# A change to a kernel

A Trainium2 kernel in raw Bass. Each change is traced through the code before it is run; then its result is given, and at the end why.

## The inputs

From the reference program:

~~~python
kernel_name = 'mk_adaln_ffn_d1_seqx_r2_156cc9'
~~~

The reference program's inputs, by name, type and shape:

~~~text
x: float32 [8, 512, 1024]
cond_1: float32 [8, 1]
L0_cond_Wq: float32 [1024, 1024]
L0_cond_Wk: float32 [1024, 1024]
L0_cond_Wv: float32 [1024, 1024]
L0_cond_Wo: float32 [1024, 1024]
L0_ffn_weight: float32 [1024, 1024]
L0_ffn_bias: float32 [1024]
~~~

## The kernel

This version passes the check below. Parts that the changes do not touch are left out, as marked.

~~~python
import concourse.bass as bass
from concourse import mybir
from contextlib import ExitStack
F32 = mybir.dt.float32
F32R = mybir.dt.float32r
BF16 = mybir.dt.bfloat16
ALU = mybir.AluOpType
ACT = mybir.ActivationFunctionType
AX = mybir.AxisListType
P = 128
B, S, D = 8, 512, 1024
DH = 64
KT = D // P
HG = 4
NG = D // DH // HG
EG = HG * DH
NBLK = HG // 2
QT = S // P
UNITS = HG * QT
STEPS = NG * B
MASKED = -3.0e38
EPS = 1e-5
MAGIC = 12582912.0
TILES = B * S // P
def due(value):
    return not isinstance(value, int) or value > 0
def apart(eng, passed):
    eng.sem_inc(passed, 1)
def adaln_ffn_kernel(nc, x, xT, cond, wq, wk, wv, wo, wf, bias, out):
    oT = nc.dram_tensor("oT_scratch", (KT, P, B, S), F32, kind="Internal").ap()
    wf_scr = nc.dram_tensor("wf_scratch", (P, KT, D), BF16, kind="Internal").ap()
    v_scr = nc.dram_tensor("v_scratch", (B, QT, P, D), F32, kind="Internal").ap()
    x_scr = nc.dram_tensor("x_scratch", (B, 7, P, 2, 2, KT // 2 * P), F32, kind="Internal").ap()
    with ExitStack() as ctx:
        def sb(name, shape, dt, scope=ctx):
            return scope.enter_context(nc.sbuf_tensor(name, shape, dt))
        def sem(name):
            return ctx.enter_context(nc.semaphore(name))
        identb = sb("identb", [P, P], BF16)
        one = sb("one", [P, 1], F32)
        stats = sb("stats", [P, 8], F32)
        wf_sums = sb("wf_sums", [P, KT], F32)
# ... lines 43 to 51 left out
        HALF = D // 2
        CH = KT // 2
# ... lines 54 to 61 left out
        WS = 7 * 2 * CH * P
        XS = 7 * 2 * 2 * CH * P
# ... lines 64 to 91 left out
        qk_tmp = [sb(f"qk_{n}", [P, S // 2], F32, one_ctx) for n in "aur"]
        v_raw = sb("v_raw", [P, QT, HG, DH], F32, one_ctx)
        v_st = sb("v_st", [P, QT, HG, 2 * DH], F32R, one_ctx)
        q_st = sb("q_st", [P, HG, S], F32R, one_ctx)
        k_st = sb("k_st", [P, HG, S], F32R, one_ctx)
        k_sw = sb("k_sw", [P, HG, S], F32R, one_ctx)
        PT_KEYS = 3 * P
        PT = 3 * PT_KEYS + S
        pt_all = sb("pt_all", [P, 4 * PT], F32R, one_ctx)
        pt_hi, pt_lo = [0, PT], [2 * PT, 3 * PT]
        prob = [sb(f"prob{i}", [P, (i + 1) * P], F32, one_ctx)[:, :] for i in range(QT)]
        o_sum = [sb(f"o_sum{i}", [P, S], F32, one_ctx) for i in range(NBLK)]
        one_ctx.close()
        yt_q = sb("yt_q", [P, 2, KT, P], BF16)
        x_tile = sb("x_tile", [P, 2, D], F32)
        x_bias = sb("x_bias", [P, 2, D], F32)
        res = sb("res", [P, 2, D], F32)
        bias_bc = sb("bias_bc", [P, D], F32)
        proj_ps = [ctx.enter_context(nc.psum_tensor(f"proj_ps{i}", [P, S], F32)) for i in range(2)]
        s_ps = [ctx.enter_context(nc.psum_tensor(f"s_ps{i}", [P, S], F32)) for i in range(2)]
        wf_totals = s_ps[0][:, S - KT:S]
        t_ps = [ctx.enter_context(nc.psum_tensor(f"t_ps{i}", [P, S], F32)) for i in range(2)]
        o_ps = [ctx.enter_context(nc.psum_tensor(f"o_ps{i}", [P, S], F32)) for i in range(2)]
        const_ready = sem("const_ready")
        cond_in = sem("cond_in")
        scale_ready = sem("scale_ready")
        qk_in = sem("qk_in")
        qk_sum_done = sem("qk_sum_done")
        qk_hi_done = sem("qk_hi_done")
        qk_lo_done = sem("qk_lo_done")
        x_in = [sem(f"x_in{c}") for c in range(7)]
        product_done = sem("product_done")
        copy_done = sem("copy_done")
        add_done = sem("add_done")
        proj_hi_done = sem("proj_hi_done")
        proj_lo_done = sem("proj_lo_done")
        k_swapped = [sem(f"k_swapped{i}") for i in range(NBLK)]
        v_in = sem("v_in")
        v_hi_done = sem("v_hi_done")
        v_lo_done = sem("v_lo_done")
        s_done = sem("s_done")
        max_may_start = sem("max_may_start")
        max_done = sem("max_done")
        exp_done = sem("exp_done")
        inv_done = sem("inv_done")
        norm_done = sem("norm_done")
        t_done = sem("t_done")
        pt_hi_done = sem("pt_hi_done")
        pt_lo_done = sem("pt_lo_done")
        pv_done = sem("pv_done")
        o_low_done = sem("o_low_done")
        o_sum_done = [sem(f"o_sum_done{i}") for i in range(2)]
        o_out = [sem(f"o_out{i}") for i in range(NBLK)]
        A11, S4, A12, S2, S1, S3, A22 = range(7)
        ORDER = [A11, A12, S2, S1, S3, S4, A22]
        PLACE_OF = {c: m for m, c in enumerate(ORDER)}
        M_P1, M_P2, M_P6, M_P5, M_P7, M_P3, M_P4 = range(7)
        ON_OTHER = (M_P2, M_P5, M_P3)
        K, Q = 0, 1
        EVAC = {(K, 0): 2, (Q, 0): 4, (K, 1): 6, (Q, 1): 8}
        NEV = 8
        def qk_bank(w, m):
            return proj_ps[(m in ON_OTHER) ^ (w == Q)][:, 0:S // 2]
        def project(pe, it, g, w, m, half):
            c = ORDER[m]
            j4, j3 = 8 * it + 4 * w, 6 * it + 3 * w
            if half == 0:
                if m == M_P1 and due(j3):
                    pe.wait_ge(add_done, j3)
                if m == M_P2 and due(j4):
                    pe.wait_ge(copy_done, j4)
                if m == M_P6:
# ... lines 164 to 184 left out
        def sum_view(w, blk, half):
            return qk_sum[w][:, blk, :].rearrange("p (t j s) -> p t j s", j=2, s=P)[:, :, half, :]
        def bank_view(w, m):
            return qk_bank(w, m).rearrange("p (t s) -> p t s", s=P)
        COPY_P1, COPY_U, COPY_P5, COPY_C21 = range(4)
        ADD_C11, ADD_C22, ADD_C12 = range(3)
        def qk_copy(act, it, w, which):
            m = (M_P1, M_P6, M_P5, M_P4)[which]
            act.wait_ge(product_done, 14 * it + 7 * w + m + 1)
            if which == COPY_C21:
                if due(count := (it - 1) * NEV + EVAC[w, 1]):
                    act.wait_ge(proj_lo_done, count)
                act.activation(sum_view(w, 1, 0), bank_view(w, m), ACT.Copy).then_inc(copy_done, 1)
            else:
                add = (ADD_C11, ADD_C12, ADD_C22)[which]
                if due(count := 6 * it + 3 * w - 2 + add):
                    act.wait_ge(add_done, count)
                act.activation(qk_tmp[which][:, :], qk_bank(w, m), ACT.Copy).then_inc(copy_done, 1)
        def qk_add(dve, it, w, which):
            m, copy, blk, half = ((M_P2, COPY_P1, 0, 0), (M_P7, COPY_P5, 1, 1), (M_P3, COPY_U, 0, 1))[which]
            dve.wait_ge(product_done, 14 * it + 7 * w + m + 1)
            dve.wait_ge(copy_done, 8 * it + 4 * w + copy + 1)
            if due(count := (it - 1) * NEV + EVAC[w, blk]):
                dve.wait_ge(proj_lo_done, count)
            dve.tensor_tensor(sum_view(w, blk, half), bank_view(w, m),
                              qk_tmp[copy][:, :].rearrange("p (t s) -> p t s", s=P), ALU.add).then_inc(add_done, 1)
        def halves(blk):
            return [(2 * blk, slice(0, DH), slice(DH, P)), (2 * blk + 1, slice(DH, P), slice(0, DH))]
        def evac_hi(act, it, w, blk):
            act.wait_ge(add_done, 6 * it + 3 * w + (3 if blk == 0 else 2))
            if blk == 1:
                act.wait_ge(copy_done, 8 * it + 4 * w + 4)
            if due(count := (it - 1) * UNITS + (blk + 1) * 2 * QT):
                act.wait_ge(s_done, count)
            if w == Q:
                act.wait_ge(scale_ready, it + 1)
            else:
                if due(count := it * 32):
                    act.wait_ge(k_swapped[blk], count)
            for head, src, _ in halves(blk):
                if w == Q:
                    act.activation(q_st[src, head, :], qk_sum[w][src, blk, :], ACT.Copy,
                                   scale=q_scale[src, 0:1]).then_inc(proj_hi_done, 1)
                else:
                    act.activation(k_st[src, head, :], qk_sum[w][src, blk, :], ACT.Copy).then_inc(proj_hi_done, 1)
        def evac_lo(dve, it, w, blk):
            for i, (head, src, dst) in enumerate(halves(blk)):
                dve.wait_ge(proj_hi_done, it * NEV + EVAC[w, blk] - 1 + i)
                if w == Q:
                    dve.scalar_tensor_tensor(out=q_st[dst, head, :], in0=qk_sum[w][src, blk, :],
                                             scalar=q_scale[src, 0:1], in1=q_st[src, head, :].bitcast(F32),
                                             op0=ALU.mult, op1=ALU.subtract).then_inc(proj_lo_done, 1)
                else:
                    dve.tensor_tensor(k_st[dst, head, :], qk_sum[w][src, blk, :], k_st[src, head, :].bitcast(F32),
                                      ALU.subtract).then_inc(proj_lo_done, 1)
        def swap_k(sp, it, blk):
            sp.wait_ge(proj_lo_done, it * NEV + EVAC[K, blk])
            heads = slice(2 * blk, 2 * blk + 2)
            sp.dma_start(k_sw[0:DH, heads, :].bitcast(F32), k_st[DH:P, heads, :].bitcast(F32)).then_inc(k_swapped[blk], 16)
            sp.dma_start(k_sw[DH:P, heads, :].bitcast(F32), k_st[0:DH, heads, :].bitcast(F32)).then_inc(k_swapped[blk], 16)
        def scores(pe, it, u):
            h, qt = divmod(u, QT)
            n = it * UNITS + u
            if u % (2 * QT) == 0:
                pe.wait_ge(k_swapped[h // 2], (it + 1) * 32)
                pe.wait_ge(proj_lo_done, it * NEV + EVAC[Q, h // 2])
            if due(count := n - 1):
                pe.wait_ge(max_done, count)
            w = (qt + 1) * P
            q = q_st[:, h, qt * P:(qt + 1) * P]
            pe.matmul(s_ps[u % 2][:, 0:w], q, k_sw[:, h, 0:w], start=True, stop=False)
            pe.matmul(s_ps[u % 2][:, 0:w], q, k_st[:, h, 0:w], start=False, stop=True).then_inc(s_done, 1)
        def mask_max(dve, it, u):
            qt = u % QT
            n = it * UNITS + u
            w = (qt + 1) * P
            dve.wait_ge(s_done, n + 1)
            if due(count := n - 3):
                dve.wait_ge(t_done, count)
            apart(dve, max_may_start)
            dve.tensor_tensor_reduce(prob[u % QT], s_ps[u % 2][:, 0:w], mask[:, S - w:S], 1.0,
                                     -MASKED, ALU.add, ALU.min, row_min[:, u % 4:u % 4 + 1]).then_inc(max_done, 1)
        def exponent(act, it, u):
            n = it * UNITS + u
            act.wait_ge(max_done, n + 1)
            act.activation(prob[u % QT], prob[u % QT], ACT.Exp, bias=row_min[:, u % 4:u % 4 + 1],
                           scale=-1.0, accum_out=row_sum[:, u % 4:u % 4 + 1]).then_inc(exp_done, 1)
        def invert(dve, it, u):
            n = it * UNITS + u
            dve.wait_ge(exp_done, n + 1)
            dve.reciprocal(row_inv[:, u % 4:u % 4 + 1], row_sum[:, u % 4:u % 4 + 1]).then_inc(inv_done, 1)
        def normalise(pool, it, u):
            w = (u % QT + 1) * P
            n = it * UNITS + u
            pool.wait_ge(inv_done, n + 1)
            pool.tensor_tensor(prob[u % QT], prob[u % QT],
                               row_inv[:, u % 4:u % 4 + 1].broadcast_to([P, w]), ALU.mult).then_inc(norm_done, 1)
        def transpose(pe, it, u):
            qt = u % QT
            n = it * UNITS + u
            pe.wait_ge(norm_done, n + 1)
            if due(count := n - 1):
                pe.wait_ge(pt_lo_done, count)
            for kb in range(qt + 1):
                mm = pe.transpose(t_ps[u % 2][:, kb * P:(kb + 1) * P], prob[u % QT][:, kb * P:(kb + 1) * P],
                                  ident[:, :])
            mm.then_inc(t_done, 1)
        def pt_view(at, qt):
            first = min(qt * P, 2 * P) if qt == QT - 1 else 0
            at = at + qt * P - first
            return pt_all[:, at:at + (qt + 1) * PT_KEYS].rearrange("p (k q) -> p k q", q=PT_KEYS)[:, :, first:first + P]
        def pt_high(act, it, u):
            h, qt = divmod(u, QT)
            n = it * UNITS + u
            act.wait_ge(t_done, n + 1)
            if qt == 0:
                if due(count := it * HG + h - 1):
                    act.wait_ge(pv_done, count)
            act.activation(pt_view(pt_hi[h % 2], qt), t_ps[u % 2][:, 0:(qt + 1) * P]
                           .rearrange("p (k q) -> p k q", q=P), ACT.Copy).then_inc(pt_hi_done, 1)
        def pt_low(dve, it, u):
            h, qt = divmod(u, QT)
            n = it * UNITS + u
            dve.wait_ge(pt_hi_done, n + 1)
            dve.tensor_tensor(pt_view(pt_lo[h % 2], qt), t_ps[u % 2][:, 0:(qt + 1) * P]
                              .rearrange("p (k q) -> p k q", q=P), pt_view(pt_hi[h % 2], qt).bitcast(F32),
                              ALU.subtract).then_inc(pt_lo_done, 1)
        def times_v(pe, it, h):
            pe.wait_ge(pt_lo_done, it * UNITS + (h + 1) * QT)
            pe.wait_ge(v_lo_done, it * HG + h + 1)
            pe.wait_ge(o_sum_done[h % 2], it * NBLK + h // 2 + 1)
            for kb in range(QT):
                q0 = kb * P
                v = v_st[:, kb, h, :]
                for part in (pt_lo, pt_hi):
                    at = part[h % 2] + kb * PT_KEYS
                    mm = pe.matmul(o_ps[h % 2][:, q0:S], v, pt_all[:, at + q0:at + S],
                                   start=(kb == 0 and part is pt_lo), stop=(kb == QT - 1 and part is pt_hi))
            mm.then_inc(pv_done, 1)
        def o_lower(act, it, h):
            n = it * HG + h
            dst = slice(0, DH) if h % 2 == 0 else slice(DH, P)
            act.wait_ge(pv_done, n + 1)
            act.wait_ge(o_out[h // 2], it * 16 + 1)
            act.activation(o_sum[h // 2][dst, :], o_ps[h % 2][DH:P, :], ACT.Copy).then_inc(o_low_done, 1)
        def o_add(dve, it, h):
            n = it * HG + h
            dst = slice(0, DH) if h % 2 == 0 else slice(DH, P)
            dve.wait_ge(o_low_done, n + 1)
            dve.tensor_tensor(o_sum[h // 2][dst, :], o_ps[h % 2][0:DH, :], o_sum[h // 2][dst, :],
                              ALU.add).then_inc(o_sum_done[h % 2], 1)
        def store_o(sp, it, g, b, blk):
            for parity in range(2):
                sp.wait_ge(o_sum_done[parity], it * NBLK + blk + 2)
            row = g * NBLK + blk
            sp.dma_start(oT[bass.ds(row, 1), :, bass.ds(b, 1), :].rearrange("a p b s -> p (a b s)"), o_sum[blk][:, :]).then_inc(o_out[blk], 16)
        def load_xq(sp, it, b, m):
            c = ORDER[m]
            if isinstance(it, int) and it == 0:
                sp.wait_ge(v_product_done, V_LAST + (3, 3, 4, 4, 5, 5, 6)[c])
            else:
                sp.wait_ge(product_done, (it - 1) * 14 + 7 + m + 1)
            sp.dma_start(xq[:, c, :, :, :, :].rearrange("p j a k s -> p (j a k s)").bitcast(F32),
                         x_scr[bass.ds(b, 1), c, :, :, :, :].rearrange("b p j a f -> p (b j a f)"))\
              .then_inc(x_in[c], 16)
        def batch_scale(dve, it, b):
            if isinstance(it, int) and it == 0:
                dve.wait_ge(cond_in, 16)
            else:
                dve.wait_ge(proj_lo_done, it * NEV)
            dve.tensor_scalar(q_scale[:, 0:1], cond_bc[:, bass.ds(b, 1)], 4.0, -float(DH) ** -0.5,
                              ALU.min, ALU.mult).then_inc(scale_ready, 1)
        def load_v(sp, it, g, b):
            if due(count := it * HG):
                sp.wait_ge(v_lo_done, count)
            sp.dma_start(v_raw[:, :, :, :].rearrange("p t h d -> p t (h d)"),
                         v_scr[bass.ds(b, 1), :, :, g * EG:(g + 1) * EG].rearrange("a t p d -> p (a t) d"))\
              .then_inc(v_in, 16)
        def split_v(pool, it, h):
            hi, lo = v_st[:, :, h, 0:DH], v_st[:, :, h, DH:2 * DH]
            pool.wait_ge(v_in, (it + 1) * 16)
            if due(count := (it - 1) * HG + h + 1):
                pool.wait_ge(pv_done, count)
            pool.tensor_tensor(hi, v_raw[:, :, h, :], one[:, 0:1].rearrange("p (a b) -> p a b", b=1)
                               .broadcast_to([P, QT, DH]), ALU.mult).then_inc(v_hi_done, 1)
            pool.wait_ge(v_hi_done, it * HG + h + 1)
            pool.tensor_tensor(lo, v_raw[:, :, h, :], hi.bitcast(F32), ALU.subtract).then_inc(v_lo_done, 1)
        def w_quad(i, j):
            return w_raw[:, j * CH:(j + 1) * CH, i * P:(i + 1) * P]
        def load_w(sp, n):
            if n >= 1:
                sp.wait_ge(qk_lo_done, 7 * n)
            sp.dma_start(w_raw, (wk, wq)[n % 2][n // 2, :, :, :]).then_inc(qk_in, 16)
# ... lines 378 to 393 left out
        K_SPLITS = {4: (0,), 8: (1,), 10: (2,), 12: (3, 4), 13: (5, 6)}
        Q_SPLITS = {5: (0,), 7: (1,), 8: (2,), 9: (3,), 10: (4,), 12: (5,), 13: (6,)}
        Q_SPLITS_FIRST = {1: (0,), 2: (1,), 4: (2,), 6: (3,), 7: (4,), 8: (5,), 9: (6,)}
        def split_parts(eng, unit, qk_for, late_for, low):
            if qk_for is not None:
                for m in K_SPLITS.get(unit, ()):
                    split_w(eng, 2 * qk_for, m, low)
            if late_for is not None:
                for m in (Q_SPLITS if late_for else Q_SPLITS_FIRST).get(unit, ()):
                    split_w(eng, 2 * late_for + 1, m, low)
        def split_w(eng, n, m, low):
            c, w, g = ORDER[m], n % 2, n // 2
            src = {A11: w_quad(0, 0), A12: w_quad(0, 1), A22: w_quad(1, 1),
# ... lines 407 to 411 left out
            else:
# ... lines 413 to 420 left out
                else:
                    eng.wait_ge(v_product_done, V_LAST + 7)
                eng.activation(wc[w][:, c, 0, :, :], src, ACT.Copy).then_inc(qk_hi_done, 1)
        y_ps = [proj_ps, s_ps]
        yt_ps = t_ps[0][:, :].bitcast(BF16)
# ... lines 426 to 451 left out
        WO_ORDER = ORDER + [KT - 1]
        WO_LOW = ["DVE", "DVE", "POOL", "DVE", "POOL", "DVE", "POOL", "DVE"]
        def load_wo(sp, i):
            k = WO_ORDER[i]
            sp.wait_ge(product_done, (STEPS - 1) * 14 + 7 + min(i, 6) + 1)
            sp.dma_start(wo_raw[:, k, :], wo[:, k, :]).then_inc(wo_in[k], 16)
        def wo_high(act, i):
            k = WO_ORDER[i]
            act.wait_ge(wo_in[k], 16)
            act.activation(wo_hi[k], wo_raw[:, k, :], ACT.Copy).then_inc(wo_hi_done, 1)
        def wo_low(eng, name, i):
            if WO_LOW[i] != name:
                return
            k = WO_ORDER[i]
            eng.wait_ge(wo_hi_done, i + 1)
            eng.tensor_tensor(wo_lo[k], wo_raw[:, k, :], wo_hi[k].bitcast(F32), ALU.subtract)\
               .then_inc(wo_lo_done[name], 1)
        def load_o(sp, t, p):
            if isinstance(t, int) and t < 2:
                sp.wait_ge(product_done, (STEPS - 1) * 14 + 7)
            else:
                if due(count := t - 1):
                    sp.wait_ge(o_lo_done, count)
            sp.dma_start(o_raw[p].rearrange("p (k s) -> p k s", s=P),
                         oT.rearrange("k p b s -> p k (b s)")[:, :, bass.ds(t * P, P)]).then_inc(o_in[p], 16)
        def o_high(eng, t, p):
            if due(count := (t - p) * 8 + 16):
                eng.wait_ge(o_in[p], count)
            if isinstance(t, int) and t < 2:
                eng.activation(o_hi[p], o_raw[p], ACT.Copy).then_inc(o_hi_done, 1)
            else:
                if due(count := 2 * t - 2):
                    eng.wait_ge(y_done, count)
                eng.tensor_tensor(o_hi[p], o_raw[p], one[:, 0:1].broadcast_to([P, D]), ALU.mult)\
                   .then_inc(o_hi_done, 1)
        def o_low_part(eng, t, p):
            eng.wait_ge(o_hi_done, t + 1)
            eng.tensor_tensor(o_lo[p], o_raw[p], o_hi[p].bitcast(F32), ALU.subtract).then_inc(o_lo_done, 1)
        def split_o(pool, t, p):
            o_high(pool, t, p)
            o_low_part(pool, t, p)
# ... lines 493 to 515 left out
        def attention_out_half(pe, t, p, half):
            for k in range(KT):
                attention_out(pe, t, p, half, k)
# ... lines 519 to 548 left out
        def transpose_y(pe, t, p):
            pe.wait_ge(yq_done, t + 1)
            if isinstance(t, int) and t == 0:
                pe.wait_ge(pt_lo_done, STEPS * UNITS)
            else:
                if due(count := t):
                    pe.wait_ge(ytq_done, count)
            for k in range(KT):
                mm = pe.transpose(yt_ps[:, k * P:(k + 1) * P], y_q[p][:, k * P:(k + 1) * P], identb[:, :])
            mm.then_inc(yt_done, 1)
        def evac_yt(act, t, p):
            act.wait_ge(yt_done, t + 1)
            if due(count := t - 1):
                act.wait_ge(f_done, count)
            act.activation(yt_q[:, p, :, :].rearrange("p k q -> p (k q)"), yt_ps, ACT.Copy)\
               .then_inc(ytq_done, 1)
        def ternary(pe, t, p):
            pe.wait_ge(ytq_done, t + 1)
            if isinstance(t, int) and t == 0:
                for parity in range(2):
                    pe.wait_ge(o_sum_done[parity], STEPS * NBLK + 1)
                pe.wait_ge(wf_q_in, 16)
            else:
# ... lines 572 to 579 left out
        def load_tile(sp, t, p):
            if isinstance(t, int) and t < 2:
                sp.wait_ge(pv_done, STEPS * HG)
            else:
                if due(count := t - 1):
                    sp.wait_ge(x_bias_done, count)
            sp.dma_start(x_tile[:, p, :], x[bass.ds(t * P, P), :]).then_inc(x_tile_in[p], 16)
        def add_bias(pool, t, p):
            if isinstance(t, int) and t == 0:
                pool.wait_ge(bias_in, 16)
            if due(count := (t - p) * 8 + 16):
                pool.wait_ge(x_tile_in[p], count)
            if due(count := t - 1):
                pool.wait_ge(res_done, count)
            pool.tensor_tensor(x_bias[:, p, :], x_tile[:, p, :], bias_bc[:, :], ALU.add).then_inc(x_bias_done, 1)
        def finish(dve, t, p):
            dve.wait_ge(f_done, t + 1)
            dve.wait_ge(q_chain, t * 6 + 6)
            dve.wait_ge(x_bias_done, t + 1)
            if due(count := (t - p) * 8 + 1):
                dve.wait_ge(out_done[p], count)
            for half in range(2):
                w = slice(half * HALF, (half + 1) * HALF)
                r = dve.scalar_tensor_tensor(out=res[:, p, w], in0=f_ps[half][:, :],
                                             scalar=stats[:, 3 * p + 2:3 * p + 3], in1=x_bias[:, p, w],
                                             op0=ALU.mult, op1=ALU.add)
            r.then_inc(res_done, 1)
        def store(sp, t, p):
            sp.wait_ge(res_done, t + 1)
            sp.dma_start(out[bass.ds(t * P, P), :], res[:, p, :]).then_inc(out_done[p], 16)
        def pairs(eng, body, end=TILES // 2):
            with eng.Fori(1, end) as i:
                for p in range(2):
                    body(i * 2 + p, p)
        PAIRS = TILES // 2
        PLAIN = 2
        V_LAST = 7 * (PAIRS - PLAIN - 1)
        B11, B22, B21, T2, T1, T3, T4 = range(7)
        A21_PLAIN = S3
        B_PLAIN = [[[T2, T1], [T3, T4]], [[B11, B21], [B22, T2]]]
        V_PIECES = [(0, 1), (1, 2), (2, 4), (4, 6), (6, 8)]
        AGAIN = {9: 0, 11: 1}
        LOADS = []
# ... lines 623 to 626 left out
        LOAD_OF = {e: i for i, e in enumerate(LOADS)}
        def parts_after(n, m):
            made = []
            if n in AGAIN:
                made.append(((AGAIN[n], True), m))
                if m >= 4:
                    made.append(((n + 1, False), m - 4))
                return made
            if n - 1 in AGAIN and m < 4:
                made.append(((n, False), m + 3))
            if n + 1 < PAIRS:
                made.append(((n + 1, False), m))
            return made
        SPLIT_COUNT = {}
        STORES = []
# ... lines 642 to 649 left out
        STORE_COUNT = {k: 1 + sum(c == k[1] for _, c in STORES[:i]) for i, k in enumerate(STORES)}
        SUMMED = [e for e in LOADS if e[0] >= PLAIN or e[1]]
# ... lines 652 to 670 left out
        v_stored = [sem(f"v_stored{i}") for i in range(4)]
        def wv_view(c, part):
            return (wv_first if c < 4 else wv_last)[:, c % 4, part, :].rearrange("p (k e) -> p k e", e=HALF)
        def wv_quad(i, j):
            return wv_raw[:, j * CH:(j + 1) * CH, i * HALF:(i + 1) * HALF]
        def xv_quad(e, i, j):
            return xv_raw[:, LOAD_OF[e] % 2, i * CH:(i + 1) * CH, j * P:(j + 1) * P]
        def xv_part(c, part):
            return xv[:, c, part, :].rearrange("p (k s) -> p k s", s=P)
        V_TMP_A, V_TMP_U, V_TMP_R, V_TMP_P = range(4)
        bank_x, bank_w, bank_z = o_ps, t_ps[0], t_ps[1]
        V_RESULT = [(0, 0, V_TMP_A), (1, 1, V_TMP_R), (1, 0, V_TMP_U), (0, 1, V_TMP_P)]
        V_RESULT_PLAIN = [(0, 0, 0), (0, 1, 1), (1, 0, 2), (1, 1, 3)]
        PLAIN_BANKS = [s_ps + proj_ps, [bank_x[0], bank_w, bank_z, bank_x[1]]]
        def v_first(n):
            return 4 * (n - PLAIN)
# ... lines 687 to 699 left out
        def load_xv_first(sp, i):
            ks = slice(i * CH, (i + 1) * CH)
            sp.dma_start(xv_raw[:, 0, ks, :], xT[0, :, ks, 0:2 * P]).then_inc(xv_first_in[i], 16)
        def load_wv(sp, i):
            for k in range(*V_PIECES[i]):
                sp.dma_start(wv_raw[:, k, :].rearrange("p (g e) -> p g e", e=EG), wv[:, :, k, :].rearrange("g p e -> p g e"))\
                  .then_inc(wv_in[i], 16)
        def store_v(sp, n, q):
            j, i, place = (V_RESULT_PLAIN if n < PLAIN else V_RESULT)[q]
            if n < PLAIN:
                sp.wait_ge(v_plain_copied, 4 * n + q + 1)
            else:
                sp.wait_ge(v_sum_done, v_first(n) + q + 1)
            sp.dma_start(v_scr[n // 2, n % 2 * 2 + j, :, i * HALF:(i + 1) * HALF], v_tmp[:, place, :])\
              .then_inc(v_stored[place], 16)
        def store_xv(sp, e, c):
            sp.wait_ge(xv_lo_done, SPLIT_COUNT[e, c])
            sp.dma_start(x_scr[e[0] // 2, c, :, e[0] % 2, :, :], xv[:, c, :, :].bitcast(F32)).then_inc(xv_stored[c], 16)
        def wv_split(eng, k, low):
            for i, c in enumerate((A11, A21_PLAIN) if k < CH else (A12, A22)):
                raw = wv_raw[:, k, i * HALF:(i + 1) * HALF]
                if low:
                    eng.wait_ge(wv_hi_done, 2 * k + i + 1)
                    eng.tensor_tensor(wv_view(c, 1)[:, k % CH, :], raw, wv_view(c, 0)[:, k % CH, :].bitcast(F32),
                                      ALU.subtract).then_inc(wv_lo_done, 1)
                else:
                    eng.activation(wv_view(c, 0)[:, k % CH, :], raw, ACT.Copy).then_inc(wv_hi_done, 1)
        WV_SUM_PLACE = {S1: (1, 1), S3: (1, 0), S2: (0, 0), S4: (0, 1)}
        WV_SUM_COUNT = {S1: 1, S3: 2, S2: 3, S4: 4}
        WS_HI_COUNT = {S4: 1, S2: 2, S1: 3, S3: 4}
        def wv_sums(dve):
            a11, a12, a21, a22 = wv_quad(0, 0), wv_quad(0, 1), wv_quad(1, 0), wv_quad(1, 1)
            dve.wait_ge(wv_lo_done, 2 * KT)
            dve.tensor_tensor(a22, a21, a22, ALU.add).then_inc(wv_sum_done, 1)
            dve.tensor_tensor(a21, a11, a21, ALU.subtract).then_inc(wv_sum_done, 1)
            dve.wait_ge(wv_sum_done, 2)
            dve.tensor_tensor(a11, a22, a11, ALU.subtract).then_inc(wv_sum_done, 1)
            dve.wait_ge(wv_sum_done, 3)
            dve.tensor_tensor(a12, a12, a11, ALU.subtract).then_inc(wv_sum_done, 1)
        def ws_high(act, c):
            act.wait_ge(wv_sum_done, WV_SUM_COUNT[c])
            if c == A21_PLAIN:
                act.wait_ge(v_plain_done, 4 * PLAIN)
            act.activation(wv_view(c, 0), wv_quad(*WV_SUM_PLACE[c]), ACT.Copy).then_inc(ws_hi_done, 1)
        def ws_low(eng, c):
            eng.wait_ge(ws_hi_done, WS_HI_COUNT[c])
            eng.tensor_tensor(wv_view(c, 1), wv_quad(*WV_SUM_PLACE[c]), wv_view(c, 0).bitcast(F32),
                              ALU.subtract).then_inc(ws_lo_done[c], 1)
        XV_PLACE = [(0, 0), (1, 1), (1, 0), (1, 1), (0, 0), (0, 1), (1, 0)]
        def xv_split_plain(eng, p, i, j, low):
            c = B_PLAIN[p][i][j]
            n = 4 * p + (2 * i + j if p == 0 else i + 2 * j)
# ... lines 752 to 758 left out
            else:
                eng.wait_ge(xv_in[1], 16)
                if c == T2:
                    eng.wait_ge(v_half_done, 1)
            eng.activation(xv_part(c, 0), raw, ACT.Copy).then_inc(xv_hi_done, 1)
        def xv_split(eng, e, c, low, n=None):
            count = SPLIT_COUNT[e, c]
            raw = xv_quad(e, *XV_PLACE[c])
# ... lines 767 to 783 left out
            if c >= T2:
                eng.wait_ge(xv_sum_done, 4 * SUMMED.index(e) + {T1: 1, T3: 2, T2: 3, T4: 4}[c])
            eng.activation(xv_part(c, 0), raw, ACT.Copy).then_inc(xv_hi_done, 1)
        def xv_next(eng, n, m, low):
            for e, c in parts_after(n, m):
                used_by = n - 1 if e == (n, False) else n
                xv_split(eng, e, c, low, used_by)
        def xv_sums(pool, e):
            b11, b12, b21, b22 = xv_quad(e, 0, 0), xv_quad(e, 0, 1), xv_quad(e, 1, 0), xv_quad(e, 1, 1)
            done = 4 * SUMMED.index(e)
            pool.wait_ge(xv_lo_done, SPLIT_COUNT[e, B11])
            pool.tensor_tensor(b11, b12, b11, ALU.subtract).then_inc(xv_sum_done, 1)
            pool.tensor_tensor(b12, b22, b12, ALU.subtract).then_inc(xv_sum_done, 1)
            pool.wait_ge(xv_lo_done, SPLIT_COUNT[e, B22])
            pool.wait_ge(xv_sum_done, done + 2)
            pool.tensor_tensor(b22, b22, b11, ALU.subtract).then_inc(xv_sum_done, 1)
            pool.wait_ge(xv_lo_done, SPLIT_COUNT[e, B21])
            pool.wait_ge(xv_sum_done, done + 3)
            pool.tensor_tensor(b21, b21, b22, ALU.subtract).then_inc(xv_sum_done, 1)
        def v_plain_slice(pe, p, j, i, k):
            c, a = B_PLAIN[p][k // CH][j], (A11, A21_PLAIN, A12, A22)[2 * (k // CH) + i]
            ks = slice(k % CH * P, (k % CH + 1) * P)
            for m, (xp, wp) in enumerate(((1, 0), (0, 1), (0, 0))):
                mm = pe.matmul(PLAIN_BANKS[p][2 * j + i][:, :], xv[:, c, xp, ks], wv_view(a, wp)[:, k % CH, :],
                               start=(k == 0 and m == 0), stop=(k == KT - 1 and m == 2))
            return mm
# ... lines 810 to 827 left out
        def v_product(pe, n, c):
# ... lines 829 to 832 left out
            if c == A11:
# ... lines 834 to 836 left out
                else:
                    pe.wait_ge(v_sum_done, done - 4)
            elif c == S4:
                bank = bank_w
                if n == PLAIN:
                    pe.wait_ge(v_plain_copied, 4 + 2)
                else:
                    pe.wait_ge(v_sum_done, done - 1)
            elif c == A12:
                bank = bank_z
                if n == PLAIN:
                    pe.wait_ge(v_plain_copied, 4 + 3)
                else:
                    pe.wait_ge(v_copy_done, done)
            elif c == S2:
                bank = bank_x[n % 2]
                pe.wait_ge(v_copy_done, done + 1)
            elif c == S1:
                bank = bank_z
                pe.wait_ge(v_sum_done, done + 1)
            elif c == S3:
                bank = bank_x[n % 2]
                pe.wait_ge(v_copy_done, done + 2)
            else:
                bank = bank_z
                pe.wait_ge(v_copy_done, done + 3)
            for k in range(CH):
                ks = slice(k * P, (k + 1) * P)
# ... lines 865 to 869 left out
        def v_plain_copy(act, n, q):
            act.wait_ge(v_plain_done, 4 * n + q + 1)
            if n >= 1:
                act.wait_ge(v_stored[q], 16 * n)
            act.activation(v_tmp[:, q, :], PLAIN_BANKS[n][q][:, :], ACT.Copy).then_inc(v_plain_copied, 1)
        def v_copy(act, n, which):
            c, bank = [(A11, bank_x[n % 2]), (S2, bank_x[n % 2]), (S1, bank_z), (A22, bank_z)][which]
            act.wait_ge(v_product_done, 7 * (n - PLAIN) + c + 1)
            act.wait_ge(v_stored[which], 16 * n)
            act.activation(v_tmp[:, which, :], bank[:, :], ACT.Copy).then_inc(v_copy_done, 1)
        def v_sum(dve, n, q):
            place = V_RESULT[q][2]
# ... lines 882 to 896 left out
        def v_ur(pool, n):
            pool.wait_ge(v_copy_done, v_first(n) + 3)
            pool.tensor_tensor(v_tmp[:, V_TMP_U, :], v_tmp[:, V_TMP_U, :], v_tmp[:, V_TMP_R, :], ALU.add)\
                .then_inc(v_ur_done, 1)
        WF_ABS_FROM, WF_FROM = 3, 7
        def load_wf(sp, n):
            if n >= 2:
                sp.wait_ge(*((wf_abs_done, n - 1) if n < KT + 2 else (wf_q_done, n - 1 - KT)))
            sp.dma_start(wf_tmp[n % 2], wf[:, n % KT, :]).then_inc(wf_in[n % 2], 16)
        def wf_abs(act, k):
            if not 0 <= k < KT:
                return
            act.wait_ge(wf_in[k % 2], (k // 2 + 1) * 16)
            act.activation(wf_tmp[k % 2], wf_tmp[k % 2], ACT.Abs, accum_out=wf_sums[:, k:k + 1])\
               .then_inc(wf_abs_done, 1)
        def wf_add_partitions(pe):
            pe.wait_ge(wf_abs_done, KT)
            pe.wait_ge(v_plain_copied, 4)
            pe.matmul(wf_totals, ones[:, :], wf_sums[:, :], start=True, stop=True).then_inc(wf_total, 1)
        def wf_scale(dve):
            dve.wait_ge(wf_total, 1)
            dve.tensor_reduce(alpha[:, 2:3], wf_totals, AX.X, ALU.add).then_inc(wf_chain, 1)
            dve.wait_ge(wf_chain, 1)
            dve.tensor_scalar(alpha[:, 0:1], alpha[:, 2:3], 1.0 / (D * D), EPS, ALU.mult, ALU.max)\
               .then_inc(wf_chain, 1)
            dve.wait_ge(wf_chain, 2)
            dve.reciprocal(alpha[:, 1:2], alpha[:, 0:1]).then_inc(wf_chain, 1)
            dve.wait_ge(wf_chain, 3)
        def wf_ternary(dve, k, part):
            if not 0 <= k < KT:
                return
            raw = wf_tmp[k % 2]
            if part == 0:
                dve.wait_ge(wf_in[k % 2], ((KT + k) // 2 + 1) * 16)
                if k >= 2:
                    dve.wait_ge(wf_stored[k % 2], k // 2 * 16)
                dve.tensor_scalar(raw, raw, alpha[:, 1:2], MAGIC, ALU.mult, ALU.add).then_inc(wf_chain, 1)
            elif part == 1:
                dve.wait_ge(wf_chain, 4 + 2 * k)
# ... lines 936 to 939 left out
        def store_wf(sp, k):
            sp.wait_ge(wf_q_done, k + 1)
            sp.dma_start(wf_scr[:, k, :], wf_out[k % 2]).then_inc(wf_stored[k % 2], 16)
        def load_wf_q(sp):
            sp.wait_ge(product_done, STEPS * 14)
            sp.dma_start(wf_q, wf_scr).then_inc(wf_q_in, 16)
        def v_sp(sp):
# ... lines 947 to 951 left out
            load_xv(sp, 1)
            sp.dma_start(cond_bc[:, :], cond.rearrange("b a -> a b").broadcast_to([P, B])).then_inc(cond_in, 16)
            load_xv(sp, 2)
            for q in range(4):
# ... lines 956 to 1004 left out
        def v_pe(pe):
            v_plain(pe)
            for n in range(PLAIN, PAIRS):
                v_product(pe, n, A11)
                v_product(pe, n, S4)
                v_product(pe, n, A12)
                if n == WF_FROM:
                    wf_add_partitions(pe)
                v_product(pe, n, S2)
                v_product(pe, n, S1)
                v_product(pe, n, S3)
                v_product(pe, n, A22)
# ... lines 1017 to 1132 left out
            def it(i):
                return i, i // B, i % B
# ... lines 1135 to 1148 left out
        def pe_step(pe, older, old, now, nxt, qk_for=None, late_for=None, last=False):
            def J(*parts_of):
                if now:
                    for i in parts_of:
                        project(pe, now[0], now[1], i // 14, i % 14 // 2, i % 2)
            def S(u):
                if u >= 14 and older:
                    scores(pe, older[0], u)
                elif u < 14 and old:
                    scores(pe, old[0], u)
            def T(u):
                if u >= 11 and older:
                    transpose(pe, older[0], u)
                elif u < 11 and old:
                    transpose(pe, old[0], u)
            def PV(h):
                if h >= 2 and older:
                    times_v(pe, older[0], h)
                elif h < 2 and old:
                    times_v(pe, old[0], h)
            def YY(k):
                if old and not now:
                    attention_out(pe, 0, 0, 0, k)
                    attention_out(pe, 0, 0, 1, k)
            def Y(*ks):
                if last and not old:
                    for k in ks:
                        attention_out(pe, 1, 1, 0, k)
# ... lines 1177 to 1242 left out
        def act_step(act, older, old, now, nxt, qk_for=None, late_for=None, last=False):
            def E(u):
                if u >= 13 and older:
                    exponent(act, older[0], u)
                elif u < 13 and old:
                    exponent(act, old[0], u)
            def H(u):
                if u >= 10 and older:
                    pt_high(act, older[0], u)
                elif u < 10 and old:
                    pt_high(act, old[0], u)
            def OL(h):
                if h >= 2 and older:
                    o_lower(act, older[0], h)
                elif h < 2 and old:
                    o_lower(act, old[0], h)
            def copy(step, w, which):
                if step:
                    qk_copy(act, step[0], w, which)
            def evacuate(step, w, blk):
                if step:
                    evac_hi(act, step[0], w, blk)
            def W(unit):
                split_parts(act, unit, qk_for, late_for, False)
            def WO(i):
                if last and (now if i == 0 else old and not now):
                    wo_high(act, i)
# ... lines 1270 to 1285 left out
            copy(now, K, COPY_U)
            H(14)
            E(1)
            WO(4)
            W(4)
            copy(now, K, COPY_P5)
            if old and not older:
                for slot in v_stored:
                    act.wait_ge(slot, PAIRS * 16)
            H(15)
            evacuate(old, K, 1)
            E(2)
            W(5)
            H(0)
            evacuate(old, Q, 1)
            E(3)
            WO(5)
            W(6)
            H(1)
            OL(3)
            E(4)
            WO(6)
            W(7)
            H(2)
            copy(now, K, COPY_C21)
            E(5)
            WO(7)
            W(8)
            H(3)
            copy(now, Q, COPY_P1)
            E(6)
            W(9)
            H(4)
            E(7)
            W(10)
            if last and now:
                o_high(act, 0, 0)
            H(5)
            OL(0)
            E(8)
            copy(now, Q, COPY_U)
            H(6)
            E(9)
            W(12)
            copy(now, Q, COPY_P5)
            H(7)
            if now and not old:
                for slot in v_stored:
                    act.wait_ge(slot, PAIRS * 16)
            evacuate(now, K, 0)
            E(10)
            WO(0)
            W(13)
            H(8)
            E(11)
            if last and now:
                o_high(act, 1, 1)
            H(9)
            OL(1)
            E(12)
            evacuate(now, Q, 0)
        def dve_step(dve, older, old, now, nxt, qk_for=None, late_for=None, last=False):
            def M(u):
                if u >= 14 and older:
                    mask_max(dve, older[0], u)
                elif u < 14 and old:
                    mask_max(dve, old[0], u)
            def I(u):
                if u >= 13 and older:
                    invert(dve, older[0], u)
                elif u < 13 and old:
                    invert(dve, old[0], u)
            def L(u):
                if u >= 10 and older:
                    pt_low(dve, older[0], u)
                elif u < 10 and old:
                    pt_low(dve, old[0], u)
            def OA(h):
                if h >= 2 and older:
                    o_add(dve, older[0], h)
                elif h < 2 and old:
                    o_add(dve, old[0], h)
            def add(w, which):
                if now:
                    qk_add(dve, now[0], w, which)
            def evacuate(step, w, blk):
                if step:
                    evac_lo(dve, step[0], w, blk)
            def W(unit):
                split_parts(dve, unit, qk_for, late_for, True)
            def WO(i):
                if last and (now if i == 0 else old and not now):
                    wo_low(dve, "DVE", i)
# ... lines 1379 to 1467 left out
        def pool_step(pool, older, old, now, nxt, qk_for=None, late_for=None, last=False):
            def N(u):
                if u >= 13 and older:
                    normalise(pool, older[0], u)
                elif u < 13 and old:
                    normalise(pool, old[0], u)
            def SV(step, h):
                if step:
                    split_v(pool, step[0], h)
            def WS(c):
                if qk_for is not None:
                    w_sum(pool, 2 * qk_for, c)
                if late_for is not None:
                    w_sum(pool, 2 * late_for + 1, c)
            def WO(i):
                if old and not now:
                    wo_low(pool, "POOL", i)
            N(13)
            N(14)
            WO(2)
            N(15)
            SV(old, 2)
            N(0)
            N(1)
            WO(4)
            N(2)
            WS(S1)
            N(3)
            WS(S3)
            SV(old, 3)
            N(4)
            WO(6)
            WS(S2)
            N(5)
            N(6)
            WS(S4)
            N(7)
            SV(now, 0)
            N(8)
            N(9)
            N(10)
            N(11)
            SV(now, 1)
            N(12)
            if older and not old:
                split_o(pool, 2, 0)
        def sp_step(sp, older, old, now, nxt, qk_for=None, late_for=None, last=False):
            ending = old and not now
            if ending:
                load_wf_q(sp)
            if old:
                swap_k(sp, old[0], 1)
            if older:
                store_o(sp, *older, 1)
            if now and not old:
                for slot in v_stored:
                    sp.wait_ge(slot, PAIRS * 16)
                for slot in xv_stored:
                    sp.wait_ge(slot, (PAIRS - PLAIN + len(AGAIN)) * 16)
            if now:
                load_v(sp, *now)
            if last and now:
                load_o(sp, 0, 0)
                load_o(sp, 1, 1)
            if nxt:
                load_xq(sp, nxt[0], nxt[2], M_P1)
                load_xq(sp, nxt[0], nxt[2], M_P2)
            if nxt:
                load_xq(sp, nxt[0], nxt[2], M_P6)
            if last and now:
                load_wo(sp, 0)
                load_wo(sp, 1)
            if now:
                swap_k(sp, now[0], 0)
            if last and now:
                for i in range(2, KT):
                    load_wo(sp, i)
            if nxt:
                load_xq(sp, nxt[0], nxt[2], M_P5)
                load_xq(sp, nxt[0], nxt[2], M_P7)
            if ending:
                load_o(sp, 2, 0)
            if qk_for is not None:
                load_w(sp, 2 * qk_for + 1)
            if late_for is not None and late_for + 1 < NG:
                load_w(sp, 2 * late_for + 2)
            if nxt:
                load_xq(sp, nxt[0], nxt[2], M_P3)
            if old:
                store_o(sp, *old, 0)
            if nxt:
                load_xq(sp, nxt[0], nxt[2], M_P4)
        CONSTS = 2 + 3 + 3
        block = ctx.enter_context(nc.Block())
        @block.sync
        def _(sp):
            v_sp(sp)
            for free in o_sum_done + o_out + out_done:
                sp.sem_inc(free, 1)
            program(sp, sp_step)
            sp.wait_ge(pv_done, STEPS * HG)
            sp.dma_start(bias_bc[:, :], bias.rearrange("(a n) -> a n", a=1).broadcast_to([P, D])).then_inc(bias_in, 16)
            load_tile(sp, 0, 0)
            load_tile(sp, 1, 1)
            def body(t, p, last=False):
                if not last:
                    load_o(sp, t + 1, 1 - p)
                load_tile(sp, t, p)
                store(sp, t - 2, p)
            for blk in range(NBLK):
                sp.wait_ge(o_out[blk], STEPS * 16 + 1)
            pairs(sp, body, TILES // 2 - 1)
# ... lines 1580 to 1595 left out
            def body(t, p):
                attention_out_half(pe, t, p, 0)
                transpose_y(pe, t - 1, 1 - p)
                attention_out_half(pe, t, p, 1)
                ternary(pe, t - 1, 1 - p)
# ... lines 1601 to 1604 left out
        def _(act):
            v_act(act)
            program(act, act_step)
            evac_yt(act, 0, 0)
            evac_yt(act, 1, 1)
            pairs(act, lambda t, p: evac_yt(act, t, p))
        @block.vector
        def _(dve):
            v_dve(dve)
            dve.wait_ge(const_ready, CONSTS)
            program(dve, dve_step)
            quantise(dve, 1, 1)
            finish(dve, 0, 0)
            def body(t, p):
                quantise(dve, t, p)
                finish(dve, t - 1, 1 - p)
            pairs(dve, body)
            finish(dve, TILES - 1, 1)
        @block.gpsimd
        def _(pool):
            fills = const_ready
            pool.memset(one[:, :], 1.0).then_inc(fills, 1)
            pool.memset(ones[:, :], 1.0).then_inc(fills, 1)
            for m in (ident, identb, mask):
# ... lines 1629 to 1639 left out
            def body(t, p, last=False):
                if not last:
                    split_o(pool, t + 1, 1 - p)
                add_bias(pool, t, p)
# ... lines 1644 to 1646 left out
def kernel(x, cond_1, L0_cond_Wq, L0_cond_Wk, L0_cond_Wv, L0_cond_Wo, L0_ffn_weight, L0_ffn_bias):
# ... lines 1648 to 1650 left out
    def grouped(w):
        return np.ascontiguousarray(np.asarray(w).reshape(NG, EG, P, KT).transpose(0, 2, 3, 1))
    def tiled(w):
        return np.ascontiguousarray(np.asarray(w).reshape(D, KT, P).transpose(2, 1, 0))
# ... lines 1655 to 1663 left out
    args = [nc.dram_tensor(n, a.shape, F32, kind="ExternalInput").ap() for n, a in arrays.items()]
    out = nc.dram_tensor("out", (B * S, D), F32, kind="ExternalOutput").ap()
# ... lines 1666 to 1669 left out
~~~

## The check

Each version is built for the chip and then run in the instruction-level simulator with its race detector on. The run must end, and the outputs must be finite and agree with the reference within bounds. A version can fail by a data race, a semaphore race, a deadlock, NaN or inf, wrong values, a read of memory that it has not written, or a refusal by the build. The simulator fills memory that was never written with NaN and refuses most reads of bytes that still belong to an earlier tile.

## Change 1, to the kernel above

~~~diff
--- before.py
+++ after.py
@@ -125,7 +125,7 @@
         add_done = sem("add_done")
         proj_hi_done = sem("proj_hi_done")
         proj_lo_done = sem("proj_lo_done")
-        k_swapped = [sem(f"k_swapped{i}") for i in range(NBLK)]
+        k_swap_done = [sem(f"k_swap_{n}_done") for n in ("low", "high")]
         v_in = sem("v_in")
         v_hi_done = sem("v_hi_done")
         v_lo_done = sem("v_lo_done")
@@ -218,9 +218,6 @@
                 act.wait_ge(s_done, count)
             if w == Q:
                 act.wait_ge(scale_ready, it + 1)
-            else:
-                if due(count := it * 32):
-                    act.wait_ge(k_swapped[blk], count)
             for head, src, _ in halves(blk):
                 if w == Q:
                     act.activation(q_st[src, head, :], qk_sum[w][src, blk, :], ACT.Copy,
@@ -237,16 +234,17 @@
                 else:
                     dve.tensor_tensor(k_st[dst, head, :], qk_sum[w][src, blk, :], k_st[src, head, :].bitcast(F32),
                                       ALU.subtract).then_inc(proj_lo_done, 1)
-        def swap_k(sp, it, blk):
-            sp.wait_ge(proj_lo_done, it * NEV + EVAC[K, blk])
+        def swap_k(eng, it, blk, part):
             heads = slice(2 * blk, 2 * blk + 2)
-            sp.dma_start(k_sw[0:DH, heads, :].bitcast(F32), k_st[DH:P, heads, :].bitcast(F32)).then_inc(k_swapped[blk], 16)
-            sp.dma_start(k_sw[DH:P, heads, :].bitcast(F32), k_st[0:DH, heads, :].bitcast(F32)).then_inc(k_swapped[blk], 16)
+            dst, src = ((slice(0, DH), slice(DH, P)), (slice(DH, P), slice(0, DH)))[part]
+            eng.wait_ge(proj_lo_done, it * NEV + EVAC[K, blk])
+            eng.activation(k_sw[dst, heads, :], k_st[src, heads, :].bitcast(F32), ACT.Copy).then_inc(k_swap_done[part], 1)
         def scores(pe, it, u):
             h, qt = divmod(u, QT)
             n = it * UNITS + u
             if u % (2 * QT) == 0:
-                pe.wait_ge(k_swapped[h // 2], (it + 1) * 32)
+                for done in k_swap_done:
+                    pe.wait_ge(done, it * NBLK + h // 2 + 1)
                 pe.wait_ge(proj_lo_done, it * NEV + EVAC[Q, h // 2])
             if due(count := n - 1):
                 pe.wait_ge(max_done, count)
@@ -1307,7 +1305,11 @@
             WO(6)
             W(7)
             H(2)
+            if old:
+                swap_k(act, old[0], 1, 0)
             copy(now, K, COPY_C21)
+            if old:
+                swap_k(act, old[0], 1, 1)
             E(5)
             WO(7)
             W(8)
@@ -1344,6 +1346,9 @@
             OL(1)
             E(12)
             evacuate(now, Q, 0)
+            if now:
+                swap_k(act, now[0], 0, 0)
+                swap_k(act, now[0], 0, 1)
         def dve_step(dve, older, old, now, nxt, qk_for=None, late_for=None, last=False):
             def M(u):
                 if u >= 14 and older:
@@ -1515,8 +1520,6 @@
             ending = old and not now
             if ending:
                 load_wf_q(sp)
-            if old:
-                swap_k(sp, old[0], 1)
             if older:
                 store_o(sp, *older, 1)
             if now and not old:
@@ -1537,8 +1540,6 @@
             if last and now:
                 load_wo(sp, 0)
                 load_wo(sp, 1)
-            if now:
-                swap_k(sp, now[0], 0)
             if last and now:
                 for i in range(2, KT):
                     load_wo(sp, i)
~~~

### Trace

1. Hunks in diff order.
   - Semaphores: two `k_swapped[blk]` become two `k_swap_done[part]`.
   - `evac_hi`: the K branch loses `act.wait_ge(k_swapped[blk], count)`.
   - `swap_k`: two DMAs on the sync queue become one `activation` Copy per `part`, from `k_st` to `k_sw`, adding 1 to `k_swap_done[part]`.
   - `scores`: waits for both semaphores at `it * NBLK + h // 2 + 1`.
   - `act_step`: swaps of `old` block 1 go after `H(2)`, around `copy(now, K, COPY_C21)`; swaps of `now` block 0 go at the end.
   - `sp_step`: both swap calls are removed.

2. Are the counts right? `NBLK = HG // 2 = 2`. Issue order on ScalarE is block 0 of step `it` at the end of the step where it is `now`, then block 1 in the next step where it is `old`, then block 0 of `it + 1` at that step's end.
   - For `it = 0`, each part goes to 1, then 2. `scores` waits for 1 at u=0 (h=0) and 2 at u=8 (h=2).
   - For `it = 5`, the values are 11 and 12, and the waits ask 5·2+0+1 = 11 and 5·2+1+1 = 12.
   - In the last step (`old`, no `now`) the block 1 swap still runs under `if old:`, reaching `STEPS * 2`.
   One engine increments each semaphore, in FIFO order, so each value has a single meaning. The two parts have separate semaphores and PE waits for both.

3. Operand legality and values. Part 0 reads `k_st[64:128, 2 heads, 512]` and writes `k_sw[0:64]`; part 1 mirrors it. Dim 0 steps single partitions on both sides; starts are 0 and 64. A shift by 64 on ScalarE already exists in `o_lower`, which reads `o_ps[...][DH:P, :]` and writes `dst = 0:64` for an even head. All memory is SBUF.
   `k_st` is F32R, read through `.bitcast(F32)` and written as F32R. Its values were already written as F32R by `evac_hi` and `evac_lo`, so copying preserves them. Do the four 64-row blocks end up right? For head 0, `k_st[0:64]` is high and `[64:128]` low; `k_sw` gets low then high, as with the DMAs. The result is the same layout.

4. Is `k_st` fully written before the swap reads it? `eng.wait_ge(proj_lo_done, it * NEV + EVAC[K, blk])` is kept. For it=0, block 0 it asks 2: both heads' `evac_lo` have finished, each after `proj_hi_done`. For block 1 it asks 6. Since the wait is met by VectorE after it consumed ScalarE's high parts, a ScalarE read of its own earlier writes is covered by a semaphore chain and not by queue order alone.

5. The removed wait in `evac_hi`: can `k_st` of it+1 be overwritten while the swap of `it` still reads? `evac_hi` keeps `act.wait_ge(s_done, count)` with `(it - 1) * UNITS + (blk + 1) * 2 * QT`; for it=1, block 0 that is 8, block 1 is 16.
   Score unit 0 waited for `k_swap_done` ≥ 1 on both parts, and unit 8 for ≥ 2, so `s_done` ≥ 8 or 16 implies the swaps completed. `evac_lo` on VectorE writes the other half after `proj_hi_done`, so it inherits that order. The lost wait is replaced by this chain.

6. Can the new write hit `k_sw` while PE reads it? The swap of it=1, block 0 waits `proj_lo_done` ≥ 10, which follows `evac_hi` at it=1, which follows `s_done` ≥ 8. The increment sits on the second matmul of unit 7; the Trainium skill's TensorE page says matmuls start and end in program order, so the first matmul, which reads `k_sw`, has ended too. Block 1 works the same with 16.

7. Can ScalarE stall for ever? The block 0 swap stands at the end of its step and needs `evac_lo(now, K, 0)`. The matching `evac_hi` is after `H(7)`, earlier on the same queue. VectorE items of that step use exponents up to E(12) and H(9), all ahead of the swap. PE needs this swap only at unit 0, and `S(u)` for u < 14 uses `old`, so that is the following step.
   The block 1 swap after `H(2)` needs `evac_lo(old, K, 1)`, whose high part is issued after `H(15)`. It would lock only if VectorE held that evacuation behind E(5), H(3) or a later ScalarE item. The VectorE order in `dve_step` is left out. PE asks for the result at unit 8, whereas E(3), E(4), H(1) and H(2) concern units 1 to 4, so no printed line closes a cycle.

8. Neighbours on ScalarE. `copy(now, K, COPY_C21)` writes `sum_view(w, 1, 0)` in `qk_sum` after `proj_lo_done` ≥ `(it - 1) * NEV + 6`. For now = it, old = it-1, this is the same threshold as the block 1 swap, so no new dependence on another engine arises. The swap touches neither `qk_sum` nor a PSUM bank.

9. Waits that left with the SP calls: `proj_lo_done` at EVAC K,1 of `old` and K,0 of `now`. Does a following DMA rely on them? `store_o` has its `o_sum_done` waits, `load_v` waits `v_lo_done`, `load_xq` and `load_wo` wait `product_done`, `load_w` waits `qk_lo_done`, `load_o` waits `product_done` or `o_lo_done`. Each guards its own buffer, as far as printed.

10. First-step reuse of memory. Formerly SP waited all `v_stored` and `xv_stored` before its first `swap_k`. ScalarE waits `v_stored` at `PAIRS * 16` before `evacuate(now, K, 0)`, so before the first new swap, but not `xv_stored`. Does `k_sw` lie over `xv`, which DMAs in `store_xv` read? The allocation lines that would tell are left out. `xv_stored` also guards the `x_scr` reads of the `load_xq` calls in `sp_step`, which stay behind it on SP, so the wait has a purpose without any overlap. From the second step, PE's `x_in` waits come after it. An overlap cannot be shown from the printed lines.

11. Weighing. Counts, layout, reuse of `k_st` and `k_sw`, and the printed ScalarE order all close. The riskiest new access is the first write of `k_sw` by ScalarE; against earlier value stores it is closed by `act.wait_ge(slot, PAIRS * 16)`, and in later steps by the `s_done` to `proj_lo_done` chain. What remains is a possible race over unseen first-phase memory, or a lock over unseen VectorE order. The forecast is a pass.

Verdict before the run: it passes the check (chance of passing: 77 in 100).

### Result

The version passed the check. It also gave the right result on a Trainium2 chip.

## Why change 1 passed

A near version failed with a data race:

~~~text
RaceCondition: Serialization hazard (Pool instruction with Q7 core 4 reading SBUF partitions 64-79 then Pool instruction with Q7 core 0 reading SBUF partitions 64-79): the earlier instruction is Pool instruction #103 and engine Pool is only synchronized with Pool instructions through #102 when the current instruction issues; two Q7 cores both reading, or both writing, the same 16 SBUF partitions at the same time can corrupt data and hang the Pool engine (seen on trn2 hardware). Make the Pool engine wait for the earlier instruction's completion before it issues the current one.
Earlier instruction:
[cut]
~~~

From that version to this one:

~~~diff
--- before.py
+++ after.py
@@ -239,10 +239,5 @@
             dst, src = ((slice(0, DH), slice(DH, P)), (slice(DH, P), slice(0, DH)))[part]
             eng.wait_ge(proj_lo_done, it * NEV + EVAC[K, blk])
-            if eng is nc.scalar:
-                eng.activation(k_sw[dst, heads, :], k_st[src, heads, :].bitcast(F32), ACT.Copy).then_inc(k_swap_done[part], 1)
-            else:
-                eng.tensor_tensor(k_sw[dst, heads, :], k_st[src, heads, :].bitcast(F32),
-                                  one[src, 0:1].rearrange("p (a b) -> p a b", b=1).broadcast_to([DH, 2, S]),
-                                  ALU.mult).then_inc(k_swap_done[part], 1)
+            eng.activation(k_sw[dst, heads, :], k_st[src, heads, :].bitcast(F32), ACT.Copy).then_inc(k_swap_done[part], 1)
         def scores(pe, it, u):
             h, qt = divmod(u, QT)
@@ -1311,5 +1306,9 @@
             W(7)
             H(2)
+            if old:
+                swap_k(act, old[0], 1, 0)
             copy(now, K, COPY_C21)
+            if old:
+                swap_k(act, old[0], 1, 1)
             E(5)
             WO(7)
@@ -1348,4 +1347,7 @@
             E(12)
             evacuate(now, Q, 0)
+            if now:
+                swap_k(act, now[0], 0, 0)
+                swap_k(act, now[0], 0, 1)
         def dve_step(dve, older, old, now, nxt, qk_for=None, late_for=None, last=False):
             def M(u):
@@ -1500,7 +1502,4 @@
             SV(old, 3)
             N(4)
-            if old:
-                swap_k(pool, old[0], 1, 0)
-                swap_k(pool, old[0], 1, 1)
             WO(6)
             WS(S2)
@@ -1516,7 +1515,4 @@
             SV(now, 1)
             N(12)
-            if now:
-                swap_k(pool, now[0], 0, 0)
-                swap_k(pool, now[0], 0, 1)
             if older and not old:
                 split_o(pool, 2, 0)
~~~

The easiest place to break was the half-swap itself: `k_sw[dst, heads, :]` and `k_st[src, heads, :]` start 64 partitions apart. This version issues both parts with `eng.activation(..., ACT.Copy)` from `act_step`, so no Q7 core takes part.

The near version ran the swap through `swap_k(pool, ...)`, as a Pool `tensor_tensor`. Cores are counted from the operand's start partition, as the core numbers in the message show. An operand starting at 64 gives partitions 64-79 to core 0; one starting at 0 gives them to core 4. The message names exactly these, both reading, with Pool synchronized only through #102 when the later instruction issues. Likely pair: a full-height Pool instruction such as `normalise` or `split_v`, then part 0, whose source is `k_st[DH:P]`; the cut message does not name them. `swap_k` waited on `proj_lo_done`, which says nothing about the preceding Pool instruction. The rule comes from the message.

On ScalarE the remaining hazards are reuse. `act.wait_ge(s_done, count)` in `evac_hi` covers `k_st`: scores of that block waited on both `k_swap_done` semaphores, so the swaps had ended. The same chain, through `proj_lo_done`, keeps a new `k_sw` write behind PE's reads.

The trace in hindsight. Steps 5 and 6 carried the reuse argument, which the near version shared: at `it` = 1, `s_done` of 8 or 16 implies the swaps and score reads of that block ended. Step 3 checked the 64-partition shift for ScalarE. The recounted semaphore values in step 2 (1 and 2, then 11 and 12) hold.

Steps 7 and 10 rested on left-out lines: the VectorE order in `dve_step` and the allocations. The pass settles both doubts for the simulator: no lock and no race over `k_sw` was reported. The chip run gave the right result, which does not by itself prove the absence of a race.

To carry over. When a copy between partition halves moves to a compute engine, check the reuse chain for both buffers; if that engine is Pool, also check that it waits for the preceding Pool instruction when the operands' start partitions differ.
